# A change to a kernel

A Trainium2 kernel in raw Bass. Each change is traced through the code before it is run; then its result is given, and at the end why.

## The inputs

From the reference program:

~~~python
kernel_name = 'mk_cond_resid_d2_seqx_r4_6ac99e'
_drawn_inputs = setup_inputs
def setup_inputs(seed: int=0):
    np.random.seed(seed)
    _w = jnp.asarray
    def _rec_inputs():
        import jax
        import jax.numpy as jnp
        _rk = jax.random.key(seed)
        x = -0.000125 + 0.9999 * jax.random.normal(jax.random.fold_in(_rk, 1), (16, 256, 256), jnp.float32)
        _lenS = 256 - jax.random.randint(jax.random.fold_in(_rk, 7), (16,), 0, max(1, 256 // 4) + 1, jnp.int32)
        _lenS2 = 256 - jax.random.randint(jax.random.fold_in(_rk, 8), (16,), 0, max(1, 256 // 4) + 1, jnp.int32)
        cond_1024 = jax.random.uniform(jax.random.fold_in(_rk, 11), (16, 256), jnp.float32, 0.0, 0.999927)
        return (x, cond_1024)
    x, cond_1024 = _rec_inputs()
    def _L0_cond_setup():
        import jax, jax.numpy as jnp
        import numpy as np
        DT = 0.001
        key = jax.random.key(seed)
        k1, k2 = jax.random.split(key)
        inputs = jax.random.normal(k1, (16, 512, 256), dtype=jnp.float32)
        initial_state = jax.random.uniform(k2, (16, 256), dtype=jnp.float32)
        return {'inputs': inputs, 'initial_state': initial_state}
    _L0_cond_all = _L0_cond_setup()
    _L0_cond_in = {k: v for k, v in _L0_cond_all.items() if k in ()}
    del _L0_cond_all
    def _L1_cond_setup():
        import jax, jax.numpy as jnp
        import numpy as np
        D, HS, HE, E, K = (256, 512, 256, 8, 2)
        B, T = (4, 256)
        N_SHARED = 1
        key = jax.random.key(seed)
        ks = jax.random.split(key, 9)
        g = lambda k, shape, s: jax.random.normal(k, shape, jnp.float32) * s
        return {'x': g(ks[0], (B, T, D), 1.0), 't_emb': g(ks[1], (B, D), 1.0), 'router_W': g(ks[2], (2 * D, E), 0.01), 'router_bias': jnp.zeros((E,), jnp.float32), 'w1': g(ks[3], (D, HS), 0.02), 'w3': g(ks[4], (D, HS), 0.02), 'w2': g(ks[5], (HS, D), 0.02), 'W1e': g(ks[6], (E, D, HE), 0.02), 'W2e': g(ks[7], (E, HE, D), 0.02)}
    _L1_cond_all = _L1_cond_setup()
    _L1_cond_in = {k: v for k, v in _L1_cond_all.items() if k in ('router_W', 'router_bias', 'w1', 'w3', 'w2', 'W1e', 'W2e')}
    del _L1_cond_all
    return {'x': x, 'cond_1024': cond_1024, 'L1_cond_router_W': _L1_cond_in['router_W'], 'L1_cond_router_bias': _L1_cond_in['router_bias'], 'L1_cond_w1': _L1_cond_in['w1'], 'L1_cond_w3': _L1_cond_in['w3'], 'L1_cond_w2': _L1_cond_in['w2'], 'L1_cond_W1e': _L1_cond_in['W1e'], 'L1_cond_W2e': _L1_cond_in['W2e']}
def setup_inputs(seed=0):
    import zlib
    import numpy as np
    out = dict(_drawn_inputs(seed))
    spreads = {'L1_cond_router_bias': (0.0, 0.646)}
    factors = {'L1_cond_router_W': 5.024, 'L1_cond_W1e': 4.891, 'L1_cond_W2e': 4.037}
    for name, (base, spread) in spreads.items():
        noise = np.random.default_rng([zlib.crc32(name.encode()), seed]).standard_normal(out[name].shape)
        drawn = base * np.exp(spread * noise) if base else spread * noise
        out[name] = jnp.asarray(drawn.astype(out[name].dtype))
    for name, factor in factors.items():
        out[name] = (out[name] * factor).astype(out[name].dtype)
    return out
~~~

## The kernel

This version passes the check below. Parts that the changes do not touch are left out, as marked.

~~~python
import concourse.bass as bass
from concourse import mybir
from contextlib import ExitStack
P = 128
T = 256
GT = 512
CHUNK = 1024
STAGE_END = (8, 24, 40, 72)
def build_spiking_moe(nc, x_t, cond_t, router_w, router_b, w_all, out, x_slots, y_rows):
    F32 = mybir.dt.float32
    F32R = mybir.dt.float32r
    I32 = mybir.dt.int32
    ALU = mybir.AluOpType
    ACT = mybir.ActivationFunctionType
    AX = mybir.AxisListType
    CC, _, N = x_t.shape
    C = CC * P
    NB = cond_t.shape[2]
    E = router_b.shape[0]
    NG = N // GT
    NS = NG // 2
    BG = GT // T
    TT = GT // P
    NT = N // P
    ROUTES = NG // 2
    RT = NT // ROUTES
    RB = NB // ROUTES
    SB = 4
    UP_S, EXP = 0, 2 * CHUNK
    SHARED_CHUNKS = EXP // CHUNK
    NCHUNK = SHARED_CHUNKS + E
    SPACE = N + P
    DUMMY = E * SPACE
    STEPS = STAGE_END[-1] // 2
    STAGES = len(STAGE_END)
    PADS = 15
# ... lines 37 to 42 stand in the diff
    W = BG * (T + 1)
    LONGEST = max(b - a for a, b in zip((0,) + STAGE_END, STAGE_END))
# ... lines 45 to 51 left out
    with ctx:
        def sb(name, shape, dt=F32):
            return ctx.enter_context(nc.sbuf_tensor(name, shape, dt))
        def sem(name):
            return ctx.enter_context(nc.semaphore(name))
# ... lines 57 to 65 stand in the diff
        x_hi = sb("x_hi", [P, CC, GT], F32R)
        x_lo = sb("x_lo", [P, CC, GT], F32R)
        parts = sb("parts", [P, 8, GT], F32R)
        works = sb("works", [P, 2 + SB, GT])
# ... lines 70 to 78 left out
        count_p = sb("count_p", [P, P])
        first_e = sb("first_e", [P, E + 1])
# ... lines 81 to 86 stand in the diff
        sel_2 = sb("sel_2", [P, RT, E])
        equal = sb("equal", [P, RT, E])
        weight = sb("weight", [P, RT, E])
        best = sb("best", [P, RT])
        first = sb("first", [P, RT])
        hot = sb("hot", [P, 2, NT, E])
        member = [sb(f"member{n}", [P, E, RT + 1]) for n in range(2)]
        prefix = sb("prefix", [P, E, RT + 1])
        slot_e = sb("slot_e", [P, E, RT])
# ... lines 96 to 107 stand in the diff
        done_t = sb("done_t", [P, E + 1])
        starts = sb("starts", [P, E + 1])
        ahead_t = sb("ahead_t", [P, E + 1])
        row_e = sb("row_e", [P, E + 1])
        row_d = sb("row_d", [P, E])
        taken = sb("taken", [P, E])
        past = sb("past", [P, LONGEST, E])
        past_d = sb("past_d", [P, LONGEST, E])
        past_n = sb("past_n", [P, LONGEST])
# ... lines 117 to 119 left out
        pad_i = sb("pad_i", [P, E], I32)
        chosen = sb("chosen", [P, 2, NT])
# ... lines 122 to 127 left out
        gate_m = sb("gate_m", [P, 2, NT])
        gate = sb("gate", [P, 2, NT])
        xt_hi = [parts[:, n, :].rearrange("p (c s) -> p c s", c=CC) for n in (0, 1)]
        xt_lo = [parts[:, n, :].rearrange("p (c s) -> p c s", c=CC) for n in (2, 3)]
# ... lines 132 to 138 stand in the diff
        all_sums = front[:, 1, :, :].rearrange("p c w -> p (c w)")
        all_floors = front[:, 2, :, :].rearrange("p c w -> p (c w)").bitcast(I32)
        all_spikes = front[:, 1, :, :].rearrange("p c (b t) -> p (c b) t", b=BG)[:, :, 0:T]
# ... lines 142 to 152 stand in the diff
        ps_x, ps_h = [ps[0], ps_d[0]], [ps[2], ps_d[1]]
        ps_r = ctx.enter_context(nc.psum_tensor("ps_r", [P, GT], F32))
        ps_t = ctx.enter_context(nc.psum_tensor("ps_t", [P, GT], F32))
        s_w = [sem(f"w_loaded{n}") for n in range(NCHUNK)]
# ... lines 157 to 160 left out
        s_const = sem("const_made")
# ... lines 162 to 171 left out
        s_x1 = sem("x1_made")
# ... lines 173 to 179 left out
        s_xev = sem("x1_rows_copied")
        s_route = sem("route_step")
        s_prefix = sem("prefixes_made")
        s_ranks = sem("ranks_summed")
        s_taken = sem("ranks_taken")
# ... lines 185 to 191 stand in the diff
        s_up = sem("up_done")
# ... lines 193 to 195 left out
        s_down = sem("down_done")
        s_base = sem("base_made")
        s_xg = [sem(f"tiles_loaded{n}") for n in range(XR)]
        s_ext = sem("exp_x_transposed")
# ... lines 200 to 204 left out
        s_ehhi = sem("exp_h_hi_made")
# ... lines 206 to 217 stand in the diff
        def rows_at(g):
            return TT * (g % NS)
        def home_of(g):
            return TT * (NS + g) if g < NS else TT * (g - NS)
        def stage_of(s):
            return sum(2 * s >= end for end in STAGE_END)
# ... lines 224 to 227 left out
        def _(sp):
            def load_x(g, c):
                n = g % 4
                if g >= 4:
                    sp.wait_ge(s_xhi, g - 3)
                    sp.wait_ge(s_xlo, g - 3)
                    sp.wait_ge(s_logit, g - 3)
# ... lines 235 to 241 stand in the diff
                    row_i[0:1, 2 * s:2 * s + 4], engines=[mybir.EngineType.SP], min_val=0,
                    max_val=DUMMY + (E - 1) * P)
                for n in range(4):
                    row_of[2 * s + n] = loaded[n]
                    row_of.pop(2 * s + n - 6, None)
            def clear_pads(a):
# ... lines 248 to 281 stand in the diff
            for k in range(SHARED_CHUNKS):
                load_w(k)
            sp.dma_start(w_down[:, :], w_all[:, NCHUNK * CHUNK:(NCHUNK + 1) * CHUNK]).then_inc(s_wdown, 16)
            sp.dma_start(rw[:, :, :], router_w).then_inc(s_small, 16)
            sp.dma_start(rb[:, :], router_b.partition_broadcast(P)).then_inc(s_small, 16)
            for g in range(1, 4):
# ... lines 288 to 316 stand in the diff
                nc.gpsimd.dma_start(w_lo[:, cols], w_all[:, cols], accum_op=ALU.add).then_inc(s_wlo[k], 16)
            def shared_step(g, n):
                if n in (0, 1, 2, 4):
                    pool.wait_ge(s_up, g * SB + (1, 2, 3, None, 4)[n])
                else:
                    pool.wait_ge(s_down, g * SB + (None, None, None, 1, None, 2, 3, 4)[n])
# ... lines 323 to 327 left out
            def scatter(r, first=0, end=RT):
                pool.wait_ge(s_slot, r + 1)
                for t in range(first, end):
                    g = (r * RT + t) // TT
                    if r < 2:
                        shared_step(1 + r + (t + 4) // 8, (t + 4) % 8)
                    else:
                        expert_step((3 if r == 2 else 10) + t // 2, t % 2 == 1)
                    pool.wait_ge(s_xev, 2 * g + 1 + t % TT // 2)
                    for k in range(2):
# ... lines 338 to 356 stand in the diff
            pool.wait_ge(s_const, 1)
            nc.gpsimd.memset(by_batch(mask[:, :])[:, :, 0:1], 0.0).then_inc(s_const, 1)
            nc.gpsimd.memset(ident[:, :], 0.0).then_inc(s_const, 1)
# ... lines 360 to 369 stand in the diff
                           allow_small_or_imprecise_dtypes=True).then_inc(s_const, 1)
            nc.gpsimd.iota(first_e[:, :], pattern=[[SPACE, E + 1]], base=0, channel_multiplier=0,
# ... lines 372 to 378 stand in the diff
                                    base=0, pattern=[[1, P]], channel_multiplier=-1).then_inc(s_const, 1)
            nc.gpsimd.memset(same_e[:, :, 0:1], 0.0).then_inc(s_const, 1)
            for k in range(SHARED_CHUNKS):
# ... lines 382 to 391 left out
            for k in range(SHARED_CHUNKS + 4, SHARED_CHUNKS + 6):
                add_w(k)
                load_w(k + 2)
            scatter(1, 0, 4)
# ... lines 396 to 412 stand in the diff
                act_e.wait_ge(s_x[g % 4][c], 16 * (g // 4 + 1))
                after(act_e, s_scan[c], g)
# ... lines 415 to 417 left out
            def round_up(g, c):
                act_e.wait_ge(s_cond, 16)
                act_e.wait_ge(s_scan[c], g + 1)
                after(act_e, s_spike, g)
                for b in range(BG):
                    nc.scalar.activation(by_batch(floors[c])[:, b, :], by_batch(sums[c])[:, b, :], ACT.Identity,
# ... lines 424 to 430 stand in the diff
            def split(g):
                act_e.wait_ge(s_x1, g + 1)
                after(act_e, s_up, g * SB)
                after(act_e, s_xlo, g)
                nc.scalar.activation(x_hi[:, :, :], x1k[g % 4][:, :, :], ACT.Copy).then_inc(s_xhi, 1)
            def split_first():
                act_e.wait_ge(s_x1, 1)
                for c in range(CC):
                    nc.scalar.activation(x_hi[:, c, :], x1k[0][:, c, :], ACT.Copy).then_inc(
                        s_xhi if c == CC - 1 else s_part, 1)
            def copy_rows(g, r):
                act_e.wait_ge(s_xt, 2 * g + r + 1)
# ... lines 443 to 450 stand in the diff
            def silu(g, b):
                act_e.wait_ge(s_up, g * SB + b + 1)
                after(act_e, s_hid, g * SB + b - 1)
                nc.scalar.activation(act[:, b % 2, :], ps[2 * (b % 2)][:, :], ACT.Silu).then_inc(s_act, 1)
            def cond_kept():
                act_e.wait_ge(s_cl, 1)
                nc.scalar.activation(cond_logit[:, :, :].rearrange("p b e -> p (b e)"), ps_r[:, PS_COND:GT],
                                     ACT.Copy).then_inc(s_clc, 1)
# ... lines 459 to 559 left out
            def experts():
                for s in range(STEPS + 3):
                    if s < STEPS:
                        act_e.wait_ge(s_ext, s + 1)
                        after(act_e, s_eup, s - 1)
                        nc.scalar.activation(xt_hi[s % 2].rearrange("p c s -> p (c s)"), ps_x[s % 2][:, :],
                                             ACT.Copy).then_inc(s_exhi, 1)
                    if 1 <= s <= STEPS:
                        act_e.wait_ge(s_eup, s)
                        after(act_e, s_eht, s - 2)
                        nc.scalar.activation(gelu[:, (s - 1) % 2, :], ps[1][:, :], ACT.Gelu).then_inc(s_ege, 1)
                    if 2 <= s <= STEPS + 1:
                        act_e.wait_ge(s_eht, s - 1)
                        after(act_e, s_edn, s - 3)
                        nc.scalar.activation(ht_hi[s % 2].rearrange("p c s -> p (c s)"), ps_h[s % 2][:, :],
# ... lines 575 to 582 stand in the diff
            make_rates(0, 0)
# ... lines 584 to 596 left out
            act_e.wait_ge(s_down, NS * SB)
            experts()
            act_e.wait_ge(s_eht, STEPS)
# ... lines 600 to 602 left out
        def _(dve):
            route_n = [0]
            gate_n = [0]
            def step_done(ins):
                route_n[0] += 1
                ins.then_inc(s_route, 1)
            def step_before():
                dve.wait_ge(s_route, route_n[0])
# ... lines 611 to 624 left out
            def spike(g):
                dve.wait_ge(s_floor, g + 1)
                rows = front[:, 2, :, :].rearrange("p c (b t) -> p (c b) t", b=BG).bitcast(I32)
# ... lines 628 to 678 left out
            def choose(r):
                tiles = slice(r * RT, (r + 1) * RT)
                dve.wait_ge(s_score, r + 1)
                step_done(nc.vector.tensor_tensor(sel[:, :, :], score[:, tiles, :],
                                                  rb[:, :].unsqueeze(1).to_broadcast([P, RT, E]), ALU.add))
# ... lines 684 to 689 stand in the diff
                yield from one_hot(r, 1, sel_2)
                step_before()
                step_done(nc.vector.tensor_tensor(member[r % 2][:, :, 1:RT + 1],
# ... lines 693 to 697 left out
                nc.vector.tensor_tensor_scan(prefix[:, :, :].rearrange("p e t -> p (e t)"),
                                             same_e[:, :, :].rearrange("p e t -> p (e t)"),
                                             member[r % 2][:, :, :].rearrange("p e t -> p (e t)"), 0.0,
                                             ALU.mult, ALU.add).then_inc(s_prefix, 1)
                yield 0.25
            def place(r):
                tiles = slice(r * RT, (r + 1) * RT)
                dve.wait_ge(s_ranks, r + 1)
                nc.vector.tensor_tensor(slot_e[:, :, :], ps_r[:, PS_RANK:PS_TOTAL].rearrange("p (e t) -> p e t", e=E),
                                        first_e[:, 0:E].unsqueeze(2).to_broadcast([P, E, RT]),
                                        ALU.add).then_inc(s_taken, 1)
                yield 0.2
                if r > 1:
                    dve.wait_ge(s_list, r - 1)
                nc.vector.tensor_scalar(n_i[:, r % 2, :], ps_r[:, PS_TOTAL:PS_TOTAL + E],
                                        P - 1.0 if r == ROUTES - 1 else 0.0, None, ALU.add).then_inc(s_taken, 1)
# ... lines 714 to 729 left out
            def tile_list(n):
# ... lines 731 to 763 left out
                step_before()
                step_done(nc.vector.tensor_reduce(past_r[:, 0:m], past_d[:, 0:m, :], axis=AX.X, op=ALU.add))
                yield 0.35
# ... lines 767 to 772 stand in the diff
                    yield 0.2
# ... lines 774 to 785 stand in the diff
                    yield 0.2
                    step_before()
                    step_done(nc.vector.scalar_tensor_tensor(taken[:, :], taken[:, :], 0.0, left[:, 1:E + 1],
                                                             ALU.max, ALU.min))
                    yield 0.2
# ... lines 791 to 823 stand in the diff
                    ins.then_inc(s_gate, 1)
# ... lines 825 to 837 stand in the diff
                need_last()
                done(nc.vector.tensor_scalar(denom_e[:, :], denom[:, :], 1e-9, None, ALU.add))
                done(nc.vector.tensor_scalar(big[:, :], denom[:, :], 1e-9, None, ALU.is_gt))
# ... lines 841 to 857 left out
            def split_lo(g):
                dve.wait_ge(s_xhi, g + 1)
                nc.vector.tensor_tensor(x_lo[:, :, :], x1k[g % 4][:, :, :], x_hi[:, :, :].bitcast(F32),
                                        ALU.subtract).then_inc(s_xlo, 1)
            def split_first():
                for c in range(CC):
# ... lines 864 to 867 left out
                    nc.vector.tensor_tensor(x_lo[:, c, :], x1k[0][:, c, :], x_hi[:, c, :].bitcast(F32),
                                            ALU.subtract).then_inc(s_xlo if c == CC - 1 else s_part, 1)
            def finish(g):
                dve.wait_ge(s_down, (g + 1) * SB)
# ... lines 872 to 893 stand in the diff
                    last.then_inc(s_cmid if k == 0 else s_comb, 1)
            def stream():
# ... lines 896 to 935 left out
                yield 0.8
# ... lines 937 to 947 stand in the diff
                    (1.3, 1.6, 1.6, 1.6, 1.6, 1.3, 1.3, 1.3, 5.3),
# ... lines 949 to 955 left out
            def shared(g, fill):
# ... lines 957 to 964 stand in the diff
                    if b == SB - 1 and g + 1 < NG and g + 1 != NS:
                        split_lo(g + 1)
                    fill(g, 2 * b + 1)
# ... lines 968 to 994 stand in the diff
                        dve.wait_ge(s_exhi, s + 1)
                        after(dve, s_eup, s - 1)
# ... lines 997 to 1002 stand in the diff
                        dve.wait_ge(s_ehhi, s - 1)
                        after(dve, s_edn, s - 3)
                        nc.vector.tensor_tensor(ht_lo[s % 2].rearrange("p c s -> p (c s)"), ps_h[s % 2][:, :],
                                                ht_hi[s % 2].rearrange("p c s -> p (c s)").bitcast(F32),
                                                ALU.subtract).then_inc(s_ehlo, 1)
# ... lines 1008 to 1010 left out
            dve.wait_ge(s_const, CONSTS)
# ... lines 1012 to 1022 left out
            for c in range(CC):
                nc.vector.tensor_tensor(cond_rw[:, c, :, :], cond[:, c, :].unsqueeze(2).to_broadcast([P, NB, E]),
                                        rw[:, CC + c, :].unsqueeze(1).to_broadcast([P, NB, E]),
                                        ALU.mult).then_inc(s_crw, 1)
# ... lines 1027 to 1036 left out
            for g in range(NS, NG):
                if g > NS:
# ... lines 1039 to 1046 stand in the diff
                nc.tensor.matmul(out, x_hi, w_hi, start=start, stop=False, skip_group_check=True)
                nc.tensor.matmul(out, x_lo, w_hi, start=False, stop=False, skip_group_check=True)
# ... lines 1049 to 1062 left out
            def down(g, b):
                pe.wait_ge(s_hid, g * SB + b + 1)
# ... lines 1065 to 1092 left out
            def ranks(r):
                pe.wait_ge(s_prefix, r + 1)
                after(pe, s_taken, 2 * r)
                dst = ps_r[:, PS_RANK:PS_TOTAL].rearrange("p (e t) -> p e t", e=E)
                nc.tensor.matmul(dst, earlier[:, :], member[r % 2][:, :, 1:RT + 1], start=True, stop=False)
                nc.tensor.matmul(dst, mask[:, 1:P + 1], prefix[:, :, 0:RT], start=False, stop=True)
                nc.tensor.matmul(ps_r[:, PS_TOTAL:PS_TOTAL + E], mask[:, 1:P + 1], prefix[:, :, RT],
                                 start=True, stop=True).then_inc(s_ranks, 1)
# ... lines 1101 to 1156 left out
            def load_experts(s):
                if s == 0 or stage_of(s - 1) < stage_of(s):
                    pe.wait_ge(s_list, stage_of(s) + 1)
                _, loaded = nc.values_load_multi_w_load_instructions(
                    exp_i[0:1, 2 * s:2 * s + 4], engines=[mybir.EngineType.PE],
                    min_val=0, max_val=(E - 1) * CHUNK)
# ... lines 1163 to 1174 left out
            def to_channels(s):
                pe.wait_ge(s_xg[s % XR], 32 * (s // XR + 1))
# ... lines 1177 to 1181 left out
                last.then_inc(s_ext, 1)
            def experts_beside(s):
# ... lines 1184 to 1193 left out
                    logits(7)
                    to_rows(6, 1)
# ... lines 1196 to 1203 stand in the diff
                pe.wait_ge(s_hid, NS * SB)
                for s in range(STEPS + 3):
                    if s % 2 == 0 and s < STEPS:
                        load_experts(s)
                    if s == 1:
                        pe.wait_ge(s_base, 2 * NS)
                    if s < STEPS:
                        to_channels(s)
                    if 1 <= s <= STEPS:
                        pe.wait_ge(s_exlo, s)
                        after(pe, s_ege, s - 1)
                        products(ps[1], xt_hi[(s - 1) % 2], xt_lo[(s - 1) % 2], s - 1, 0).then_inc(s_eup, 1)
# ... lines 1216 to 1224 left out
                    if s == STEPS + 2:
                        pe.wait_ge(s_xlo, NS + 1)
# ... lines 1227 to 1243 left out
def kernel(**inputs):
# ... lines 1245 to 1249 left out
    B, seq, C = x.shape
    CC = C // P
    N = B * seq
    w1, w3, w2 = f["L1_cond_w1"], f["L1_cond_w3"], f["L1_cond_w2"]
    w1e, w2e = f["L1_cond_W1e"], f["L1_cond_W2e"]
    E = w1e.shape[0]
# ... lines 1256 to 1274 left out
    F32 = mybir.dt.float32
# ... lines 1276 to 1283 stand in the diff
~~~

## The check

Each version is built for the chip and then run in the instruction-level simulator with its race detector on. The run must end, and the outputs must be finite and agree with the reference within bounds. A version can fail by a data race, a semaphore race, a deadlock, NaN or inf, wrong values, a read of memory that it has not written, or a refusal by the build. The simulator fills memory that was never written with NaN and refuses most reads of bytes that still belong to an earlier tile. The race detector takes semaphore waits and drains, with what follows from them, as order. Queue order serves between TensorE's matmuls and transposes, except in the row-tile case below; on another engine it does not order a compute instruction's write after an earlier compute instruction's read, whatever the distance. It also counts as data races, when nothing orders them, two engines on one PSUM bank and 32-partition quadrant, reads included; two matmuls from different row tiles of one tiling mode into one bank and quadrant; and two Pool instructions in which different Q7 cores both read or both write the same 16 partitions, the cores being counted from each operand's start partition. A wait on an engine's compute instruction covers its earlier compute instructions. Most reads of SBUF or PSUM bytes last written under another tensor's name are refused, padding included.

## Change 1, to the kernel above

~~~diff
--- before.py
+++ after.py
@@ -37,6 +37,8 @@
     XR = 4
     UNITS = NT // 2
     YR = 5
+    YB = 10
+    CW = C + 2
     DT = 0.001
     PER_SPIKE = 999.99993896484375
     THIRD = 1.0 / 3.0
@@ -57,9 +59,9 @@
         w_hi = sb("w_hi", [P, NCHUNK * CHUNK], F32R)
         w_lo = sb("w_lo", [P, NCHUNK * CHUNK], F32R)
         w_down = sb("w_down", [P, CHUNK])
-        base = sb("base", [P, NT, C])
+        base = sb("base", [P, NT, CW])
         w_raw_s = base[:, NT - 4 * SHARED_CHUNKS:NT, :].rearrange("p (k t) c -> p k (t c)", k=SHARED_CHUNKS)
-        xg = sb("xg", [P, XR, 2, C])
+        xg = sb("xg", [P, XR, 2, CW])
         w_raw_e = xg[:, :, :, :].rearrange("p (k r) u c -> p k (r u c)", k=2)
         x1k = [sb(f"x1_{n}", [P, CC, GT]) for n in range(4)]
         front = sb("front", [P, 3, CC, W])
@@ -81,6 +83,7 @@
         back_e = sb("back_e", [P, E])
         same_e = sb("same_e", [P, E, RT + 1])
         zeros = sb("zeros", [P, C])
+        nowhere = sb("nowhere", [P, 2 * E, 2])
         logit = sb("logit", [P, RT, E])
         score = sb("score", [P, NT, E])
         sel = sb("sel", [P, RT, E])
@@ -96,12 +99,9 @@
         hot_s = sb("hot_s", [P, 2, RT, E])
         slot_f = sb("slot_f", [P, 2, NT])
         slot_i = sb("slot_i", [P, 2, NT], I32)
-        y_i = sb("y_i", [P, 2, NT], I32)
-        turn = sb("turn", [P, E, STAGES])
-        shift = sb("shift", [P, 1 + E * STAGES])
-        hot_s_flat = hot_s[:, :, :, :].rearrange("p k t e -> p (k t e)")
-        shift_d = hot_s_flat[:, 0:E * STAGES]
-        shift_s = hot_s_flat[:, E * STAGES:E * STAGES + 2 * NT]
+        token = sb("token", [P, NT])
+        tile_e = sb("tile_e", [P, 2 * STEPS])
+        y_row = sb("y_row", [P, 2 * STEPS], I32)
         n_i = sb("n_i", [P, 2, E], I32)
         t_i = sb("t_i", [P, E], I32)
         left = sb("left", [P, E + 1])
@@ -132,7 +132,7 @@
         ht_hi = [parts[:, n, :].rearrange("p (c s) -> p c s", c=CC) for n in (4, 5)]
         ht_lo = [parts[:, n, :].rearrange("p (c s) -> p c s", c=CC) for n in (6, 7)]
         act, hid = works[:, 0:2, :], works[:, 2:2 + SB, :]
-        gelu, y_sb = works[:, 0:2, :], works[:, 2:4, :]
+        gelu = works[:, 0:2, :]
         rates = [front[:, 0, c, :] for c in range(CC)]
         sums = [front[:, 1, c, :] for c in range(CC)]
         floors = [front[:, 2, c, :].bitcast(I32) for c in range(CC)]
@@ -142,11 +142,11 @@
         def by_batch(row):
             return row.rearrange("p (b t) -> p b t", b=BG)
         front_flat = front[:, :, :, :].rearrange("p n c w -> p (n c w)")
-        turned = [front_flat[:, n * NT * E * STAGES:(n + 1) * NT * E * STAGES].rearrange(
-            "p (t s) -> p t s", t=NT) for n in range(2)]
-        first_hid = front_flat[:, 0:2 * GT].rearrange("p (b s) -> p b s", b=2)
-        hot_g = front_flat[:, 0:2 * NT * E].rearrange("p (k t e) -> p k t e", k=2, t=NT)
-        yv = [xg[:, 2 * n:2 * n + 2, :, :].rearrange("p r u c -> p (r u) c") for n in range(2)]
+        more = front_flat[:, 0:6 * GT].rearrange("p (b s) -> p b s", b=6)
+        first_hid = more[:, 4:6, :]
+        y_sb = [works[:, 2 + n, :] for n in range(SB)] + [more[:, n, :] for n in range(YB - SB)]
+        hot_g = [past, past_d]
+        yv = [w_raw_e[:, n, 0:CHUNK].rearrange("p (q c) -> p q c", q=4) for n in range(2)]
         yv += [front_flat[:, n * 4 * C:(n + 1) * 4 * C].rearrange("p (q c) -> p q c", q=4) for n in range(YR - 2)]
         ps = [ctx.enter_context(nc.psum_tensor(f"ps{n}", [P, GT], F32)) for n in range(4)]
         ps_d = [ctx.enter_context(nc.psum_tensor(f"ps_d{n}", [P, GT], F32)) for n in range(2)]
@@ -185,7 +185,7 @@
         s_slot = sem("slots_made")
         s_list = sem("tile_list_made")
         s_gate = sem("gate_step")
-        s_yidx = sem("y_index_step")
+        s_yrow = sem("y_rows_found")
         s_scat = [sem(f"x1_rows_scattered{n}") for n in range(ROUTES)]
         s_dummy = sem("dummy_rows_cleared")
         s_pad = sem("pad_rows_cleared")
@@ -206,12 +206,12 @@
         s_ehlo = sem("exp_h_lo_made")
         s_edn = sem("exp_down_done")
         s_ey = sem("exp_y_copied")
-        s_yst = [sem(f"y_stored{n}") for n in range(2)]
-        s_yv = [sem(f"y_gathered{n}") for n in range(YR)]
+        s_yst = [sem(f"y_scattered{n}") for n in range(YB)]
+        s_yv = [sem(f"y_loaded{n}") for n in range(YR)]
         s_cmid = sem("first_choice_added")
         s_comb = sem("unit_summed")
         s_out = sem("out_stored")
-        CONSTS, GATE_STEPS, Y_STEPS = 19, 11, 8
+        CONSTS, GATE_STEPS = 21, 12
         def after(engine, semaphore, value):
             if value > 0:
                 engine.wait_ge(semaphore, value)
@@ -235,7 +235,7 @@
                     sp.wait_ge(s_xt, 2 * (g - 3))
                 sp.dma_start(x1k[n][:, c, :], x_t[c, :, bass.ds(g * GT, GT)]).then_inc(s_x[n][c], 16)
             def load_w(k):
-                sp.dma_start(w_raw_s[:, k, :], w_all[:, k * CHUNK:(k + 1) * CHUNK]).then_inc(s_w[k], 16)
+                sp.dma_start(w_raw_s[:, k, 0:CHUNK], w_all[:, k * CHUNK:(k + 1) * CHUNK]).then_inc(s_w[k], 16)
             row_of = {}
             def load_rows(s):
                 _, loaded = nc.values_load_multi_w_load_instructions(
@@ -248,34 +248,41 @@
                 sp.wait_ge(s_list, STAGES)
                 sp.wait_ge(s_const, CONSTS)
                 _, loaded = nc.values_load_multi_w_load_instructions(
-                    pad_i[0:1, a:a + 4], engines=[mybir.EngineType.SP], min_val=0, max_val=DUMMY - P)
-                for n in range(4):
-                    sp.dma_start(x_slots[bass.ds(loaded[n], P), :], zeros[:, :]).then_inc(s_pad, 16)
+                    pad_i[0:1, a:a + 2], engines=[mybir.EngineType.SP], min_val=0, max_val=DUMMY - P)
+                for n in range(2):
+                    sp.dma_start(x_slots[bass.ds(loaded[n], P), 0:C], zeros[:, :]).then_inc(s_pad, 16)
+                    sp.dma_start(x_slots[bass.ds(loaded[n], P), C:CW], nowhere[:, a + n, :]).then_inc(s_pad, 16)
             def load_tiles(s):
                 n = stage_of(s)
                 if s == 0 or stage_of(s - 1) < n:
                     sp.wait_ge(s_list, n + 1)
                     sp.wait_ge(s_scat[n], 16 * 2 * RT)
                     if n == STAGES - 1:
-                        sp.wait_ge(s_dummy, 16)
-                        sp.wait_ge(s_pad, 16 * E)
+                        sp.wait_ge(s_dummy, 32)
+                        sp.wait_ge(s_pad, 32 * E)
                 if s < XR:
                     sp.wait_ge(s_wneg, NCHUNK)
                 if s % 2 == 0:
                     load_rows(s)
                 after(sp, s_ext, s - XR + 1)
+                after(sp, s_yrow, 2 * (s - XR + 1))
                 for u in range(2):
                     sp.dma_start(xg[:, s % XR, u, :], x_slots[bass.ds(row_of[2 * s + u], P), :]
                                  ).then_inc(s_xg[s % XR], 16)
-            def store_y(s):
-                sp.wait_ge(s_ey, s + 1)
-                sp.dma_start(y_rows[bass.ds(s * 2 * P, 2 * P), :].rearrange("(u p) c -> p u c", p=P),
-                             y_sb[:, s % 2, :].rearrange("p (u c) -> p u c", u=2)).then_inc(s_yst[s % 2], 16)
+            def load_y(u):
+                after(sp, s_comb, u - YR + 1)
+                if u == YR - 1:
+                    sp.wait_ge(s_down, NS * SB + 2)
+                sp.dma_start(yv[u % YR].rearrange("p (t k) c -> p t k c", t=2),
+                             y_rows[bass.ds(u * 4 * P, 4 * P), :].rearrange("(t p k) c -> p t k c", t=2, p=P)
+                             ).then_inc(s_yv[u % YR], 16)
             def store_out(u):
                 sp.wait_ge(s_comb, u + 1)
+                if u >= 2 * NS:
+                    sp.wait_ge(s_base, u + 1)
                 at = home_of(u // 2) + 2 * (u % 2)
                 sp.dma_start(out[bass.ds(u * 2 * P, 2 * P), :].rearrange("(t p) c -> p t c", p=P),
-                             base[:, bass.ds(at, 2), :]).then_inc(s_out, 16)
+                             base[:, bass.ds(at, 2), 0:C]).then_inc(s_out, 16)
             load_x(0, 0)
             sp.dma_start(cond[:, :, :], cond_t).then_inc(s_cond, 16)
             load_x(0, 1)
@@ -288,29 +295,35 @@
                 for c in range(CC):
                     load_x(g, c)
             sp.wait_ge(s_const, CONSTS)
-            sp.dma_start(x_slots[bass.ds(DUMMY, E * P), :].rearrange("(p t) c -> p t c", p=P),
-                         zeros[:, :].unsqueeze(1).to_broadcast([P, E, C])).then_inc(s_dummy, 16)
+            dummy = x_slots[bass.ds(DUMMY, E * P), :].rearrange("(t p) c -> p t c", p=P)
+            sp.dma_start(dummy[:, :, 0:C], zeros[:, :].unsqueeze(1).to_broadcast([P, E, C])).then_inc(s_dummy, 16)
+            sp.dma_start(dummy[:, :, C:CW], nowhere[:, E:2 * E, :]).then_inc(s_dummy, 16)
             for g in range(4, NG):
                 for c in range(CC):
                     load_x(g, c)
             for s in range(3):
                 load_tiles(s)
-            for s in range(STEPS + 3):
-                if s >= 3:
-                    store_y(s - 3)
-                if s + 3 < STEPS:
-                    load_tiles(s + 3)
-                if s in (PADS, PADS + 1):
-                    clear_pads(4 * (s - PADS))
+            for s in range(3, STEPS):
+                load_tiles(s)
+                if PADS <= s < PADS + E // 2:
+                    clear_pads(2 * (s - PADS))
+            for n in range(YB):
+                sp.wait_ge(s_yst[n], 32 * len(range(n, STEPS, YB)))
+            sp.wait_ge(s_ext, STEPS)
+            sp.wait_ge(s_yrow, 2 * STEPS)
+            for u in range(YR):
+                load_y(u)
             for u in range(UNITS):
                 store_out(u)
+                if u + YR < UNITS:
+                    load_y(u + YR)
             sp.wait_ge(s_out, 16 * UNITS)
         @block.gpsimd
         def _(pool):
             def load_w(k):
                 if k >= SHARED_CHUNKS + 2:
                     pool.wait_ge(s_wneg, k - 1)
-                nc.gpsimd.dma_start(w_raw_e[:, k % 2, :], w_all[:, k * CHUNK:(k + 1) * CHUNK]).then_inc(s_w[k], 16)
+                nc.gpsimd.dma_start(w_raw_e[:, k % 2, 0:CHUNK], w_all[:, k * CHUNK:(k + 1) * CHUNK]).then_inc(s_w[k], 16)
             def add_w(k):
                 cols = slice(k * CHUNK, (k + 1) * CHUNK)
                 pool.wait_ge(s_wneg, k + 1)
@@ -338,19 +351,13 @@
                         nc.gpsimd.indirect_dma_start(
                             x_slots, bass.IndirectOffsetOnAxis(ap=slot_i[:, k, r * RT + t:r * RT + t + 1], axis=0),
                             base[:, rows_at(g) + t % TT, :], None).then_inc(s_scat[r], 16)
-            def gather_y(u):
-                par = u % YR
-                after(pool, s_comb, u - YR + 1)
-                if u == 2:
-                    pool.wait_ge(s_down, NS * SB + 2)
-                for t in range(2):
-                    if 2 * u + t >= 4:
-                        shared_step(NS + (2 * u + t - 4) // 8, (2 * u + t - 4) % 8)
-                    for k in range(2):
-                        nc.gpsimd.indirect_dma_start(
-                            yv[par][:, 2 * t + k, :], None, y_rows,
-                            bass.IndirectOffsetOnAxis(ap=y_i[:, k, 2 * u + t:2 * u + t + 1], axis=0)
-                        ).then_inc(s_yv[par], 16)
+            def scatter_y(s):
+                pool.wait_ge(s_ey, s + 1)
+                pool.wait_ge(s_yrow, 2 * (s + 1))
+                for u in range(2):
+                    nc.gpsimd.indirect_dma_start(
+                        y_rows, bass.IndirectOffsetOnAxis(ap=y_row[:, 2 * s + u:2 * s + u + 1], axis=0),
+                        y_sb[s % YB][:, u * C:(u + 1) * C], None).then_inc(s_yst[s % YB], 16)
             nc.gpsimd.memset(mask[:, :], 1.0).then_inc(s_const, 1)
             nc.gpsimd.memset(by_batch(rates[0])[:, :, 0:1], 0.0).then_inc(s_const, 1)
             nc.gpsimd.memset(by_batch(rates[1])[:, :, 0:1], 0.0).then_inc(s_const, 1)
@@ -360,10 +367,12 @@
             nc.gpsimd.memset(earlier[:, :], 1.0).then_inc(s_const, 1)
             nc.gpsimd.memset(same_e[:, :, :], 1.0).then_inc(s_const, 1)
             nc.gpsimd.memset(zeros[:, :], 0.0).then_inc(s_const, 1)
+            nc.gpsimd.memset(nowhere[:, :, :], 0.0).then_inc(s_const, 1)
             nc.gpsimd.memset(member[0][:, :, 0:1], 0.0).then_inc(s_const, 1)
             nc.gpsimd.memset(done_t[:, :], 0.0).then_inc(s_const, 1)
             nc.gpsimd.memset(left[:, :], 0.0).then_inc(s_const, 1)
-            nc.gpsimd.memset(shift[:, 0:1], 0.0).then_inc(s_const, 1)
+            nc.gpsimd.iota(token[:, :], pattern=[[2 * P, NT]], base=0, channel_multiplier=2,
+                           allow_small_or_imprecise_dtypes=True).then_inc(s_const, 1)
             nc.gpsimd.iota(count[:, :], pattern=[[1, P]], base=0, channel_multiplier=0,
                            allow_small_or_imprecise_dtypes=True).then_inc(s_const, 1)
             nc.gpsimd.iota(count_p[:, :], pattern=[[P, P]], base=0, channel_multiplier=0,
@@ -372,7 +381,9 @@
                            allow_small_or_imprecise_dtypes=True).then_inc(s_const, 1)
             nc.gpsimd.iota(back_e[:, :], pattern=[[-1, E]], base=E, channel_multiplier=0,
                            allow_small_or_imprecise_dtypes=True).then_inc(s_const, 1)
-            pool.wait_ge(s_const, 16)
+            pool.wait_ge(s_const, 17)
+            nc.gpsimd.iota(nowhere[:, :, 0], pattern=[[P, 2 * E]], base=2 * N, channel_multiplier=1,
+                           allow_small_or_imprecise_dtypes=True).then_inc(s_const, 1)
             nc.gpsimd.affine_select(out=ident[:, :], in_=ident[:, :], compare_op=ALU.not_equal, fill=1.0,
                                     base=0, pattern=[[-1, P]], channel_multiplier=1).then_inc(s_const, 1)
             nc.gpsimd.affine_select(out=earlier[:, :], in_=earlier[:, :], compare_op=ALU.is_gt, fill=0.0,
@@ -396,17 +407,16 @@
             for k in range(SHARED_CHUNKS + 6, NCHUNK):
                 add_w(k)
             scatter(1, 4, RT)
-            for r in range(2, ROUTES):
-                scatter(r)
+            scatter(2)
+            scatter_y(0)
+            scatter_y(1)
+            scatter(3, 0, 4)
+            scatter_y(2)
+            scatter(3, 4, RT)
+            for s in range(3, STEPS):
+                scatter_y(s)
             for k in range(NCHUNK):
                 pool.wait_ge(s_wlo[k], 16)
-            for n in range(2):
-                pool.wait_ge(s_yst[n], 16 * STEPS // 2)
-            pool.wait_ge(s_ext, STEPS)
-            pool.wait_ge(s_gate, GATE_STEPS)
-            pool.wait_ge(s_yidx, Y_STEPS)
-            for u in range(UNITS):
-                gather_y(u)
         @block.scalar
         def _(act_e):
             def make_rates(g, c):
@@ -424,7 +434,7 @@
                                          bias=cond[:, c, BG * g + b:BG * g + b + 1]).then_inc(s_int[c], 1)
             def split_w(k):
                 act_e.wait_ge(s_w[k], 16)
-                raw = w_raw_s[:, k, :] if k < SHARED_CHUNKS else w_raw_e[:, k % 2, :]
+                raw = w_raw_s[:, k, 0:CHUNK] if k < SHARED_CHUNKS else w_raw_e[:, k % 2, 0:CHUNK]
                 cols = slice(k * CHUNK, (k + 1) * CHUNK)
                 nc.scalar.activation(w_hi[:, cols], raw, ACT.Copy)
                 nc.scalar.activation(w_lo[:, cols], raw, ACT.Copy, scale=-1.0).then_inc(s_wneg, 1)
@@ -443,8 +453,8 @@
                 if g >= NS:
                     act_e.wait_ge(s_scat[(g - NS) // 2], 16 * 2 * RT)
                     act_e.wait_ge(s_base, 2 * (g - NS + 1))
-                nc.scalar.activation(base[:, bass.ds(rows_at(g) + 2 * r, 2), :].rearrange("p t c -> p (t c)"),
-                                     ps_t[:, :], ACT.Copy).then_inc(s_xev, 1)
+                nc.scalar.activation(base[:, bass.ds(rows_at(g) + 2 * r, 2), 0:C],
+                                     ps_t[:, :].rearrange("p (t c) -> p t c", t=2), ACT.Copy).then_inc(s_xev, 1)
             def scores(r):
                 act_e.wait_ge(s_lsum, r + 1)
                 nc.scalar.activation(score[:, r * RT:(r + 1) * RT, :], logit[:, :, :], ACT.Sigmoid).then_inc(s_score, 1)
@@ -575,8 +585,10 @@
                                              ACT.Copy).then_inc(s_ehhi, 1)
                     if 3 <= s:
                         act_e.wait_ge(s_edn, s - 2)
-                        after(act_e, s_yst[(s - 3) % 2], 16 * ((s - 3) // 2))
-                        nc.scalar.activation(y_sb[:, (s - 3) % 2, :], ps[3][:, :], ACT.Copy).then_inc(s_ey, 1)
+                        after(act_e, s_yst[(s - 3) % YB], 32 * ((s - 3) // YB))
+                        if s - 3 == SB:
+                            act_e.wait_ge(s_x1, NG)
+                        nc.scalar.activation(y_sb[(s - 3) % YB], ps[3][:, :], ACT.Copy).then_inc(s_ey, 1)
                     if s == STEPS + 2:
                         silu(NS, 0)
                     experts_beside(s)
@@ -684,6 +696,14 @@
                 yield 0.2
                 yield from one_hot(r, 0, sel)
                 step_before()
+                if r >= 2:
+                    dve.wait_ge(s_scat[r - 2], 16 * 2 * RT)
+                rows = slice(rows_at(2 * r), rows_at(2 * r) + RT)
+                step_done(nc.vector.tensor_copy(base[:, rows, C + 1], first[:, :]))
+                yield 0.2
+                step_done(nc.vector.tensor_copy(base[:, rows, C], token[:, tiles]))
+                yield 0.2
+                step_before()
                 step_done(nc.vector.scalar_tensor_tensor(sel_2[:, :, :], hot[:, 0, tiles, :], -1.0e30, sel[:, :, :],
                                                          ALU.mult, ALU.add))
                 yield 0.2
@@ -767,6 +787,8 @@
                 step_done(nc.vector.tensor_scalar(exp_i[:, a:b], past_n[0:1, 0:m], E - 1.0, float(CHUNK),
                                                   ALU.min, ALU.mult))
                 yield 0.2
+                step_done(nc.vector.tensor_scalar(tile_e[:, a:b], past_n[:, 0:m], -1.0, float(E), ALU.mult, ALU.add))
+                yield 0.2
                 if last:
                     step_done(nc.vector.scalar_tensor_tensor(pad_i[:, :], n_i[:, n % 2, :], -(P - 1.0), first_e[:, 0:E],
                                                              ALU.add, ALU.add))
@@ -774,12 +796,6 @@
                 step_before()
                 nc.vector.scalar_tensor_tensor(row_i[:, a:b], past_r[0:1, 0:m], row_e[0:1, 0:1], count_p[0:1, 0:m],
                                                ALU.add, ALU.add).then_inc(s_list, 1)
-                yield 0.2
-                step_done(nc.vector.tensor_scalar(shift[:, 1:].rearrange("p (e n) -> p e n", e=E)[:, :, n], row_e[:, 0:E],
-                                                  -1.0, float(a * P), ALU.mult, ALU.add))
-                yield 0.2
-                step_done(nc.vector.scalar_tensor_tensor(turn[:, :, n], done_t[:, 0:E], float(P), first_e[:, 0:E],
-                                                         ALU.mult, ALU.add))
                 yield 0.2
                 if not last:
                     step_done(nc.vector.tensor_scalar(taken[:, :], starts[:, 0:E], -1.0, float(m), ALU.mult, ALU.add))
@@ -791,33 +807,6 @@
                     step_before()
                     step_done(nc.vector.tensor_tensor(done_t[:, 0:E], done_t[:, 0:E], taken[:, :], ALU.add))
                     yield 0.2
-            def y_index():
-                dve.wait_ge(s_route, route_n[0])
-                dve.wait_ge(s_x1, NG)
-                dve.wait_ge(s_gate, GATE_STEPS)
-                nc.vector.tensor_tensor(shift_d[:, :], shift[:, 1:], shift[:, 0:E * STAGES],
-                                        ALU.subtract).then_inc(s_yidx, 1)
-                yield 0.2
-                for k in range(2):
-                    nc.vector.tensor_tensor(turned[k], slot_f[:, k, :].unsqueeze(2).to_broadcast([P, NT, E * STAGES]),
-                                            turn[:, :, :].rearrange("p e n -> p (e n)").unsqueeze(1)
-                                            .to_broadcast([P, NT, E * STAGES]), ALU.is_ge).then_inc(s_yidx, 1)
-                    yield 1.2
-                for k in range(2):
-                    dve.wait_ge(s_yidx, 2 + k)
-                    nc.vector.tensor_tensor(turned[k], turned[k],
-                                            shift_d[:, :].unsqueeze(1).to_broadcast([P, NT, E * STAGES]),
-                                            ALU.mult).then_inc(s_yidx, 1)
-                    yield 1.2
-                for k in range(2):
-                    dve.wait_ge(s_yidx, 4 + k)
-                    nc.vector.tensor_reduce(shift_s[:, k * NT:(k + 1) * NT], turned[k], axis=AX.X,
-                                            op=ALU.add).then_inc(s_yidx, 1)
-                    yield 1.2
-                dve.wait_ge(s_yidx, Y_STEPS - 1)
-                nc.vector.tensor_tensor(y_i[:, :, :].rearrange("p k t -> p (k t)"), shift_s[:, :],
-                                        slot_f[:, :, :].rearrange("p k t -> p (k t)"), ALU.add).then_inc(s_yidx, 1)
-                yield 0.2
             def gates():
                 def done(ins):
                     gate_n[0] += 1
@@ -825,13 +814,13 @@
                 def need_last():
                     dve.wait_ge(s_gate, gate_n[0])
                 dve.wait_ge(s_route, route_n[0])
-                dve.wait_ge(s_x1, NG)
                 for k in range(2):
-                    done(nc.vector.tensor_tensor(hot_g[:, k, :, :], hot[:, k, :, :], score[:, :, :], ALU.mult))
+                    done(nc.vector.tensor_tensor(hot_g[k][:, :, :], hot[:, k, :, :], score[:, :, :], ALU.mult))
                     yield 0.4
                 need_last()
-                done(nc.vector.tensor_reduce(chosen[:, :, :], hot_g[:, :, :, :], axis=AX.X, op=ALU.add))
-                yield 0.7
+                for k in range(2):
+                    done(nc.vector.tensor_reduce(chosen[:, k, :], hot_g[k][:, :, :], axis=AX.X, op=ALU.add))
+                    yield 0.4
                 need_last()
                 done(nc.vector.tensor_tensor(denom[:, :], chosen[:, 0, :], chosen[:, 1, :], ALU.add))
                 yield 0.2
@@ -872,22 +861,26 @@
                 dve.wait_ge(s_xev, 2 * (g + 1))
                 if g < NS:
                     dve.wait_ge(s_wneg, SHARED_CHUNKS)
-                else:
-                    dve.wait_ge(s_scat[g // 2], 16 * 2 * RT)
+                if g >= NS:
+                    dve.wait_ge(s_comb, 2 * (g + 1))
                 for d in range(2):
-                    rows = base[:, bass.ds(rows_at(g) + 2 * d, 2), :].rearrange("p t c -> p (t c)")
-                    home = base[:, bass.ds(home_of(g) + 2 * d, 2), :].rearrange("p t c -> p (t c)")
-                    nc.vector.scalar_tensor_tensor(home, ps_d[d][:, :], THIRD, rows,
+                    rows = base[:, bass.ds(rows_at(g) + 2 * d, 2), 0:C]
+                    home = base[:, bass.ds(home_of(g) + 2 * d, 2), 0:C]
+                    nc.vector.scalar_tensor_tensor(home, ps_d[d][:, :].rearrange("p (t c) -> p t c", t=2), THIRD, rows,
                                                    ALU.mult, ALU.add).then_inc(s_base, 1)
             def unit(u):
                 par, seen, at = u % YR, u // YR + 1, home_of(u // 2) + 2 * (u % 2)
-                dve.wait_ge(s_base, 2 * (u // 2 + 1))
-                dve.wait_ge(s_yv[par], 4 * 16 * seen)
+                if u < 2 * NS:
+                    dve.wait_ge(s_base, 2 * (u // 2 + 1))
+                else:
+                    dve.wait_ge(s_scat[u // 4], 16 * 2 * RT)
+                dve.wait_ge(s_gate, GATE_STEPS)
+                dve.wait_ge(s_yv[par], 16 * seen)
                 for k in range(2):
                     if k == 1:
                         dve.wait_ge(s_cmid, u + 1)
                     for t in range(2):
-                        tile = base[:, at + t, :]
+                        tile = base[:, at + t, 0:C]
                         last = nc.vector.scalar_tensor_tensor(tile, yv[par][:, 2 * t + k, :],
                                                               gate[:, k, 2 * u + t:2 * u + t + 1], tile,
                                                               ALU.mult, ALU.add)
@@ -937,11 +930,10 @@
                 yield from keep_logits(3)
                 yield 2.4
                 yield from choose(3)
-                yield 2.4
+                yield 3.4
                 yield from place(3)
                 yield from tile_list(3)
                 yield from gates()
-                yield from y_index()
             aside = stream()
             FILL = ((0.0, 0.7, 2.2, 1.6, 1.6, 1.3, 1.6, 1.4, 3.3),
                     (0.0, 1.1, 1.6, 1.6, 1.2, 1.2, 1.2, 1.2, 4.8),
@@ -957,8 +949,10 @@
                 for b in range(SB):
                     dve.wait_ge(s_act, g * SB + b + 1)
                     after(dve, s_down, g * SB + b + 1 - SB)
-                    if g == NS + 1 and b < 2:
-                        dve.wait_ge(s_yst[b], 16 * STEPS // 2)
+                    if g == NS and b < 2:
+                        dve.wait_ge(s_yst[8 + b], 32 * len(range(8 + b, STEPS, YB)))
+                    elif g == NS or (g == NS + 1 and b < 2):
+                        dve.wait_ge(s_yst[b], 32 * len(range(b, STEPS, YB)))
                     nc.vector.tensor_tensor(hid_of(g, b), act[:, b % 2, :], ps[2 * (b % 2) + 1][:, :],
                                             ALU.mult).then_inc(s_hid, 1)
                     fill(g, 2 * b)
@@ -968,27 +962,11 @@
             def fill_early(g, at):
                 beside(FILL[g][at + 1])
             def fill_late(g, at):
-                if g == 4 and at == 5:
-                    unit(0)
-                elif g == 4 and at == 7:
-                    unit(1)
-                    unit(2)
-                elif g == 5 and at in (1, 3):
-                    unit(3 + at // 2)
-                elif g == 5 and at == 5:
-                    unit(5)
-                elif g == 5 and at == 7:
-                    unit(6)
-                elif g == 6 and at in (1, 3):
-                    unit(7 + at // 2)
-                elif g == 6 and at == 5:
-                    unit(9)
-                elif g == 6 and at == 7:
-                    unit(10)
-                elif g == 7 and at in (1, 3):
-                    unit(11 + at // 2)
-                elif g == 7 and at == 5:
-                    unit(13)
+                n = {(4, 3): (0,), (4, 4): (1,), (4, 5): (2,), (4, 7): (3,), (5, 1): (4,), (5, 3): (5,),
+                     (5, 4): (6,), (5, 5): (7,), (5, 7): (8,), (6, 1): (9,), (6, 3): (10,), (6, 4): (11,),
+                     (6, 5): (12,), (6, 7): (13,), (7, 1): (14,), (7, 3): (15,)}.get((g, at), ())
+                for u in n:
+                    unit(u)
             def experts():
                 for s in range(STEPS + 2):
                     if s < STEPS:
@@ -997,6 +975,14 @@
                         nc.vector.tensor_tensor(xt_lo[s % 2].rearrange("p c s -> p (c s)"), ps_x[s % 2][:, :],
                                                 xt_hi[s % 2].rearrange("p c s -> p (c s)").bitcast(F32),
                                                 ALU.subtract).then_inc(s_exlo, 1)
+                    if s < STEPS:
+                        if s == 0 or stage_of(s - 1) < stage_of(s):
+                            dve.wait_ge(s_list, stage_of(s) + 1)
+                        for u in range(2):
+                            nc.vector.scalar_tensor_tensor(
+                                y_row[:, 2 * s + u:2 * s + u + 1], xg[:, s % XR, u, C + 1:C + 2],
+                                tile_e[:, 2 * s + u:2 * s + u + 1], xg[:, s % XR, u, C:C + 1],
+                                ALU.not_equal, ALU.add).then_inc(s_yrow, 1)
                     if s > 0:
                         beside(EXPERT_FILL[s < 13])
                     if 2 <= s:
@@ -1039,8 +1025,6 @@
                     finish(g - 1)
                 shared(g, fill_late)
             finish(NG - 1)
-            unit(14)
-            unit(15)
         @block.tensor
         def _(pe):
             def three(out, x_hi, x_lo, w_hi, w_lo, start, stop):
@@ -1196,8 +1180,8 @@
                 elif s == 6:
                     to_rows(7, 0)
                 elif s == 8:
+                    ranks(3)
                     to_rows(7, 1)
-                    ranks(3)
             def experts():
                 for k in range(SHARED_CHUNKS, NCHUNK):
                     w_ready(k)
@@ -1276,8 +1260,8 @@
     aps = [nc.dram_tensor(n, a.shape, mybir.dt.from_np(a.dtype), kind="ExternalInput").ap() for n, a in arrays.items()]
     out = nc.dram_tensor("out", (N, C), F32, kind="ExternalOutput").ap()
     slots = E * (N + P) + E * P
-    x_slots = nc.dram_tensor("x_slots", (slots, C), F32, kind="Internal").ap()
-    y_rows = nc.dram_tensor("y_rows", (STAGE_END[-1] * P, C), F32, kind="Internal").ap()
+    x_slots = nc.dram_tensor("x_slots", (slots, C + 2), F32, kind="Internal").ap()
+    y_rows = nc.dram_tensor("y_rows", (2 * N + 2 * E * P + P, C), F32, kind="Internal").ap()
     build_spiking_moe(nc, *aps, out, x_slots, y_rows)
     r = run_bass_kernel_spmd(nc, [arrays], core_ids=[0])
     return r.results[0]["out"].reshape(B, seq, C)
~~~

### Trace

1. Hunks in order.
- Constants: YB=10, CW=C+2=258. `base` and `xg` become CW wide. `nowhere` is added, and `token`, `tile_e`, `y_row` replace `y_i`, `turn`, `shift`.
- Views: `y_sb` becomes ten slots in `works` and `front`, `first_hid` moves to `more[:, 4:6]`, `hot_g` is `past`/`past_d`, and `yv[0:2]` lies in `xg`.
- Semaphores: `s_yrow` replaces `s_yidx`, `s_yst` has ten members, CONSTS=21, GATE_STEPS=12.
- SP: pads and dummies get extra columns, `load_y` replaces `store_y`, and the tile loop is rewritten.
- Pool: `scatter_y` replaces `gather_y`; constants are added.
- ACT: strided `base` writes; the y copy has new waits.
- DVE: `choose` writes columns C and C+1, `tile_list` writes `tile_e`, `y_index` is gone, `gates`, `finish`, `unit`, `shared`, `fill_late` and `experts` change, and the trailing `unit(14)`, `unit(15)` go.
- PE: `ranks(3)` goes before `to_rows(7, 1)`. Host: DRAM shapes grow.

2. Sizes: N=4096, NG=8, NS=4, NT=32, UNITS=16, E=8, RT=8, STEPS=36. New SBUF is 256+64+128+128+288+288=1152 bytes per partition against 516 removed, a small growth. The total cannot be formed because some declarations are left out.

3. Do the constants count right? 19, minus the `shift` memset, plus the `nowhere` memset, `token` and the `nowhere` iota, gives 21. The wait before the dependent iota moves from 16 to 17 and includes the `nowhere` memset. GATE_STEPS gains one because `chosen` is reduced in two instructions: 12.

4. Are the y rows right? `token` is 2(128t+p). The printed `back_e` is E-e, so `first` appears to be E-e (the body of `one_hot` is left out), and `tile_e` is E-past_n. `ALU.not_equal, ALU.add` gives 2·token+k, which matches `(t p k)` in `load_y`. `nowhere` reaches 8192+128·15+127=10239, plus one is 10240, below 8192+2048+128=10368 rows. Pad and dummy collision: a partly filled tile uses at most 127 pad rows, so expert 7 ends at 8192+7·128+126+1=9215. The dummies start at 9216. They do not meet.

5. Are `base` columns C and C+1 written before the scatter? `rows_at(2*r)` is 0, 8, 0, 8 with RT=8, the rows that `scatter(r)` sends. Reuse at r=2 and 3 waits for `s_scat[r - 2]` at 256. The `first` read is ordered before the second `one_hot` by `step_before()`. Where `choose(2)` falls in the stream is left out.

6. Can `xg` be reloaded too early? `load_tiles(4)` waits `s_ext` 1 and `s_yrow` 2, which is tile 0's two index instructions. `load_tiles(35)` waits 32 and 64, covering tile 31. DVE reads `xg` after `s_exhi`, which follows ACT's `s_ext`, which follows PE's load wait.

7. Pads: at s=15 to 18, `clear_pads` takes 0, 2, 4, 6, each four DMAs of 16. The sum is 256=32·8 before s=20. SP needs `s_list` 4 after tile 15, so DVE must issue `tile_list(3)` before it waits for tile 16; EXPERT_FILL is left out, so that remains unproved.

8. y slots: s=0 writes slot 0, s=10 waits `s_yst[0]` 32, and s=35 writes slot 5 after 96. Slot 4 waits `s_x1` NG before using `front`. Group 4 hid b=0,1 uses slots 8,9 and waits 3·32; b=2,3 uses `works` 4,5, which are slots 2,3 with 4·32 each. Those targets agree. `load_y(4)` covers `first_hid` and waits `s_down` 18, so it follows both reads.

9. `gates` overwrites `past` and `past_d` after the `s_route` wait. The last `row_i` instruction may still be running, but it reads `past_r`, `row_e` and `count_p`, not those.

10. Now `finish`: `if g >= NS: dve.wait_ge(s_comb, 2 * (g + 1))`. The reason is visible: for g>=4, `home_of(g)` is TT·(g-4), equal to `rows_at(g)`. `unit` for u>=8 now updates it before `finish`, with no `s_base` wait. Who increments `s_comb`? Only `last.then_inc(s_cmid if k == 0 else s_comb, 1)` in `unit`, once per unit, on DVE. The question is whether all required units stand earlier in DVE's own stream.

11. By hand, with the loop `for g in range(NS, NG)`, `if g > NS:` then `finish(g - 1)`, then `shared(g, fill_late)`:
- g=4: no finish; `fill_late` runs units 0, 1, 2, 3 at (4,3), (4,4), (4,5), (4,7). `s_comb` can reach 4.
- g=5: `finish(4)` comes first and waits `s_comb` 10. Units 4 to 9 are behind it: 4 at (5,1), 8 at (5,7), 9 at (6,1).
DVE would wait on increments of its own later instructions. For comparison, `finish(5)` would want 12 with 9 units issued, `finish(6)` 14 with 14 issued, and `finish(7)` 16 with 16. Only the last two are consistent.

12. Can anything else release it? SP's `load_y` only increments `s_yv`; `store_out` reads `s_comb`. `shared` reaches units only through `fill`, and the printed dictionary lists each unit once. Its left-out context would have to issue six extra units, which nothing printed suggests. With g=4 the wait is 2·5=10, not a smaller number, so the arithmetic stands.

13. Consequence: DVE stops at `finish(4)`. `s_hid` for group 5 never comes, PE stops waiting for it, SP stops on `s_comb` 5 in its interleaved stores, and the run cannot end. This needs no particular schedule. The data paths in steps 4 to 9 close except for the unseen stream timings, which could only stop the run sooner in the same way. The forecast is a deadlock on DVE waiting for its own later units.

Verdict before the run: it deadlocks (chance of passing: 4 in 100).

### Result

The version deadlocked.

~~~text
DeadlockException: Deadlock detected!
simulate(): machine quiescent with 31 timeline(s) still parked — deadlock:
  core 0 I-1412: parked on SemWait { wait: SyncWait { sync_type: semaphore, id: 204, ant_name: Some("unit_summed"), wait_mode: sem_ge_imm, wait_value: Some(5), wait_reg: None }, receive_overhead_ns: 0 }
  core 0 I-2801: parked on SemWait { wait: SyncWait { sync_type: semaphore, id: 168, ant_name: Some("up_done"), wait_mode: sem_ge_imm, wait_value: Some(23), wait_reg: None }, receive_overhead_ns: 4 }
  core 0 I-3776: parked on SemWait { wait: SyncWait { sync_type: semaphore, id: 204, ant_name: Some("unit_summed"), wait_mode: sem_ge_imm, wait_value: Some(10), wait_reg: None }, receive_overhead_ns: 7 }
  core 0 I-8967: parked on SemWait { wait: SyncWait { sync_type: semaphore, id: 170, ant_name: Some("hidden_made"), wait_mode: sem_ge_imm, wait_value: Some(21), wait_reg: None }, receive_overhead_ns: 29 }
[cut]
~~~

## Trying a fix

Steps 10, 11 and 13 found this fault. DVE is parked on `unit_summed` 10 in `finish(4)`; SP on 5 in `store_out(4)`; `hidden_made` 21 and `up_done` 23 belong to group 5. A repair must order units 8 to 11 after their `finish`, units 12 to 15 before theirs.

~~~diff
--- before.py
+++ after.py
@@ -862,5 +862,7 @@
                 if g < NS:
                     dve.wait_ge(s_wneg, SHARED_CHUNKS)
-                if g >= NS:
+                elif g < NS + 2:
+                    dve.wait_ge(s_scat[g // 2], 16 * 2 * RT)
+                else:
                     dve.wait_ge(s_comb, 2 * (g + 1))
                 for d in range(2):
@@ -871,5 +873,5 @@
             def unit(u):
                 par, seen, at = u % YR, u // YR + 1, home_of(u // 2) + 2 * (u % 2)
-                if u < 2 * NS:
+                if u < 2 * (NS + 2):
                     dve.wait_ge(s_base, 2 * (u // 2 + 1))
                 else:
~~~

`finish(4)` and `finish(5)` wait for `s_scat[2]`, and units 8 to 11 for `s_base` 10 or 12, both raised by earlier DVE instructions. `finish(6)` and `finish(7)` keep `s_comb` 14 and 16, already issued. Each in-place pair stays ordered, and `store_out` waits for both sums. No count or space changes. What remains is a race or wrong value in the late groups, which the stopped run never reached. Chance of passing: 85 in 100.

The patched version passed the check.

The run confirms that the cycle is gone and that the whole version passes in the simulator; the patched version was not run on a chip. The patch cures the fault. It takes nothing from the printed schedule: units 8 to 11 already stood behind their `finish` in DVE's stream, and units 12 to 15 keep their place before theirs. "A repair must order" holds only for the printed schedule: moving entries of `fill_late` is another place to mend. The two edits were not tested apart.

## Why change 1 failed

An in-order engine cannot pass a wait whose missing increments stand only later in its own stream. The rule comes from the code's instruction order. The Trainium skill's page "PSUM — Partial Sum Buffer" gives VectorE's queue as strict FIFO, so a chip would hang too; not run. Before the change `finish` waited on `s_scat` for g>=4 and `unit` on `s_base`, both satisfied without later DVE instructions.

The trace in hindsight. The forecast was right. Step 11 decided it, and step 13 holds with it. Step 10 names the right wait and the only source of its increments, but its clause that `unit` for u>=8 updates the rows before `finish` is too wide. In the printed order it is true of units 12 to 15 only; units 8 to 11 stand behind their `finish`.

Step 12 leaned on left-out context around `shared`; the result settles that no extra units let DVE past the wait. Step 7's doubt about `tile_list(3)` timing is settled for the simulator, since the run reached group 5. Step 4 inferred the meaning of `first` from an unprinted `one_hot`; the deadlock says nothing about it. The patched version leaves that row arithmetic alone and passes.

To carry over. When a change adds a semaphore wait whose increments come from the same engine's instruction stream, raises its target, or moves the wait or the increments, count, for every loop trip, how many increments are issued before the wait and compare that with its target. The last trip can agree while an earlier one cannot.
